# Attention phase: causal masking of the row-maximum pass moved from the tensor engine to the vector engine, with new mask and scratch buffers and a shallower output ring

A Trainium2 kernel in raw Bass, reviewed for correctness before it was run.

## The reference

~~~python
import numpy as np
import jax
import jax.numpy as jnp
def _softmax(x, axis=-1):
    return jax.nn.softmax(x, axis=axis)
def _gelu(x):
    return jax.nn.gelu(x, approximate=True)
def _silu(x):
    return jax.nn.silu(x)
def _sigmoid(x):
    return jax.nn.sigmoid(x)
def _layernorm(x, axis=-1, eps=1e-05):
    m = jnp.mean(x, axis=axis, keepdims=True)
    v = jnp.var(x, axis=axis, keepdims=True)
    return (x - m) / jnp.sqrt(v + eps)
def _scatter_add(tgt, idx, src, axis=0):
    return tgt.at[idx].add(src)
def _segment_sum(src, seg, n):
    return jax.ops.segment_sum(src, seg, n)
kernel_name = 'mk_flamingo_gated_d2_seqx_r2_9564f7'
def setup_inputs(seed: int=0):
    np.random.seed(seed)
    _w = jnp.asarray
    def _rec_inputs():
        import jax
        import jax.numpy as jnp
        _rk = jax.random.key(seed)
        x = -0.0002928 + 1 * jax.random.normal(jax.random.fold_in(_rk, 1), (2, 1024, 512), jnp.float32)
        _lenS = 1024 - jax.random.randint(jax.random.fold_in(_rk, 7), (2,), 0, max(1, 1024 // 4) + 1, jnp.int32)
        _lenS2 = 2048 - jax.random.randint(jax.random.fold_in(_rk, 8), (2,), 0, max(1, 2048 // 4) + 1, jnp.int32)
        _ctx_512P = jax.random.normal(jax.random.fold_in(_rk, 11), (2, 16, 256), jnp.float32)
        _ctx_512c = jax.random.dirichlet(jax.random.fold_in(_rk, 511), 0.3 * jnp.ones((16,), jnp.float32), (2, 2048))
        _ctx_512t = jnp.einsum('bsk,bkd->bsd', _ctx_512c, _ctx_512P)
        _ctx_512t = _ctx_512t * jax.lax.rsqrt(jnp.mean(jnp.square(_ctx_512t)) + 1e-12) * 0.953939
        ctx_512 = 0.00222621 + 0.99962 * (_ctx_512t + 0.3 * jax.random.normal(jax.random.fold_in(_rk, 611), (2, 2048, 256), jnp.float32))
        _g = jax.random.normal(jax.random.fold_in(_rk, 9001), (2, 2), jnp.float32)
        _g = jnp.sign(_g) * jnp.maximum(jnp.abs(_g), 1.0) + (_g == 0) * 1.0
        g_xattn = _g[0]
        g_ffn = _g[1]
        return (x, ctx_512, g_xattn, g_ffn)
    x, ctx_512, g_xattn, g_ffn = _rec_inputs()
    def _L0_xattn_setup():
        import jax, jax.numpy as jnp
        import numpy as np
        B, T, TC, C, CC, H = (2, 1024, 256, 512, 256, 16)
        D = C // H
        def _heads(t):
            b, l, _ = t.shape
            return t.reshape(b, l, H, D).transpose(0, 2, 1, 3)
        key = jax.random.key(seed)
        ks = jax.random.split(key, 18)
        w = lambda k, i, o: jax.random.normal(k, (i, o), jnp.float32) / np.sqrt(i).astype(np.float32)
        return {'x': jax.random.normal(ks[0], (B, T, C), jnp.float32), 'cross_input': jax.random.normal(ks[1], (B, TC, CC), jnp.float32), 'Wk': w(ks[2], C, C), 'bk': jnp.zeros((C,), jnp.float32), 'Wq': w(ks[3], C, C), 'bq': jnp.zeros((C,), jnp.float32), 'Wv': w(ks[4], C, C), 'bv': jnp.zeros((C,), jnp.float32), 'Wck': w(ks[5], CC, C), 'bck': jnp.zeros((C,), jnp.float32), 'Wcq': w(ks[6], C, C), 'bcq': jnp.zeros((C,), jnp.float32), 'Wcv': w(ks[7], CC, C), 'bcv': jnp.zeros((C,), jnp.float32), 'Wp': w(ks[8], C, C), 'bp': jnp.zeros((C,), jnp.float32)}
    _L0_xattn_all = _L0_xattn_setup()
    _L0_xattn_in = {k: v for k, v in _L0_xattn_all.items() if k in ('Wk', 'bk', 'Wq', 'bq', 'Wv', 'bv', 'Wck', 'bck', 'Wcq', 'bcq', 'Wcv', 'bcv', 'Wp', 'bp')}
    del _L0_xattn_all
    def _L0_ffn_setup():
        import jax, jax.numpy as jnp
        import numpy as np
        CAPACITY_FACTOR = 1.0
        key = jax.random.key(seed)
        ks = jax.random.split(key, 5)
        B, S, D, E, F = (2, 1024, 512, 8, 2048)
        x = jax.random.normal(ks[0], (B, S, D), dtype=jnp.float32)
        Ws = jax.random.normal(ks[1], (D, E), dtype=jnp.float32) * (1.0 / np.sqrt(D))
        bs = jnp.zeros((E,), dtype=jnp.float32)
        W1 = jax.random.normal(ks[2], (E, D, F), dtype=jnp.float32) * (1.0 / np.sqrt(D))
        b1 = jnp.zeros((E, F), dtype=jnp.float32)
        W2 = jax.random.normal(ks[3], (E, F, D), dtype=jnp.float32) * (1.0 / np.sqrt(F))
        b2 = jnp.zeros((E, D), dtype=jnp.float32)
        return {'x': x, 'Ws': Ws, 'bs': bs, 'W1': W1, 'b1': b1, 'W2': W2, 'b2': b2}
    _L0_ffn_all = _L0_ffn_setup()
    _L0_ffn_in = {k: v for k, v in _L0_ffn_all.items() if k in ('Ws', 'bs', 'W1', 'b1', 'W2', 'b2')}
    del _L0_ffn_all
    def _L1_xattn_setup():
        import jax, jax.numpy as jnp
        import numpy as np
        HEADS = 16
        D_MODEL = 512
        IMG_MODEL = 256
        D_K = D_MODEL // HEADS
        key = jax.random.key(seed)
        ks = jax.random.split(key, 12)
        B, LQ, LKV = (8, 1024, 512)
        s_dm = 1.0 / np.sqrt(D_MODEL)
        s_im = 1.0 / np.sqrt(IMG_MODEL)
        return {'q': jax.random.normal(ks[0], (B, LQ, D_MODEL), jnp.float32), 'k': jax.random.normal(ks[1], (B, LKV, IMG_MODEL), jnp.float32), 'v': jax.random.normal(ks[2], (B, LKV, IMG_MODEL), jnp.float32), 'Wq': jax.random.normal(ks[3], (D_MODEL, D_MODEL), jnp.float32) * s_dm, 'bq': jnp.zeros((D_MODEL,), jnp.float32), 'Wk': jax.random.normal(ks[4], (IMG_MODEL, D_MODEL), jnp.float32) * s_im, 'bk': jnp.zeros((D_MODEL,), jnp.float32), 'Wv': jax.random.normal(ks[5], (IMG_MODEL, D_MODEL), jnp.float32) * s_im, 'bv': jnp.zeros((D_MODEL,), jnp.float32), 'Wo': jax.random.normal(ks[6], (D_MODEL, D_MODEL), jnp.float32) * s_dm, 'bo': jnp.zeros((D_MODEL,), jnp.float32)}
    _L1_xattn_all = _L1_xattn_setup()
    _L1_xattn_in = {k: v for k, v in _L1_xattn_all.items() if k in ('Wq', 'bq', 'Wk', 'bk', 'Wv', 'bv', 'Wo', 'bo')}
    del _L1_xattn_all
    def _L1_ffn_setup():
        import jax, jax.numpy as jnp
        import numpy as np
        from math import ceil
        CAPACITY_FACTOR = 2.0
        MIN_CAPACITY = 4
        key = jax.random.key(seed)
        ks = jax.random.split(key, 4)
        B, S, D, Di, E = (4, 1024, 512, 2048, 8)
        x = jax.random.normal(ks[0], (B, S, D), dtype=jnp.float32)
        Wr = jax.random.normal(ks[1], (D, E), dtype=jnp.float32) * D ** (-0.5)
        W1 = jax.random.normal(ks[2], (E, D, Di), dtype=jnp.float32) * D ** (-0.5)
        b1 = jnp.zeros((E, Di), dtype=jnp.float32)
        W2 = jax.random.normal(ks[3], (E, Di, D), dtype=jnp.float32) * Di ** (-0.5)
        b2 = jnp.zeros((E, D), dtype=jnp.float32)
        return {'x': x, 'Wr': Wr, 'W1': W1, 'b1': b1, 'W2': W2, 'b2': b2}
    _L1_ffn_all = _L1_ffn_setup()
    _L1_ffn_in = {k: v for k, v in _L1_ffn_all.items() if k in ('Wr', 'W1', 'b1', 'W2', 'b2')}
    del _L1_ffn_all
    return {'x': x, 'ctx_512': ctx_512, 'g_xattn': g_xattn, 'g_ffn': g_ffn, 'L0_xattn_Wk': _L0_xattn_in['Wk'], 'L0_xattn_bk': _L0_xattn_in['bk'], 'L0_xattn_Wq': _L0_xattn_in['Wq'], 'L0_xattn_bq': _L0_xattn_in['bq'], 'L0_xattn_Wv': _L0_xattn_in['Wv'], 'L0_xattn_bv': _L0_xattn_in['bv'], 'L0_xattn_Wck': _L0_xattn_in['Wck'], 'L0_xattn_bck': _L0_xattn_in['bck'], 'L0_xattn_Wcq': _L0_xattn_in['Wcq'], 'L0_xattn_bcq': _L0_xattn_in['bcq'], 'L0_xattn_Wcv': _L0_xattn_in['Wcv'], 'L0_xattn_bcv': _L0_xattn_in['bcv'], 'L0_xattn_Wp': _L0_xattn_in['Wp'], 'L0_xattn_bp': _L0_xattn_in['bp'], 'L0_ffn_Ws': _L0_ffn_in['Ws'], 'L0_ffn_bs': _L0_ffn_in['bs'], 'L0_ffn_W1': _L0_ffn_in['W1'], 'L0_ffn_b1': _L0_ffn_in['b1'], 'L0_ffn_W2': _L0_ffn_in['W2'], 'L0_ffn_b2': _L0_ffn_in['b2'], 'L1_xattn_Wq': _L1_xattn_in['Wq'], 'L1_xattn_bq': _L1_xattn_in['bq'], 'L1_xattn_Wk': _L1_xattn_in['Wk'], 'L1_xattn_bk': _L1_xattn_in['bk'], 'L1_xattn_Wv': _L1_xattn_in['Wv'], 'L1_xattn_bv': _L1_xattn_in['bv'], 'L1_xattn_Wo': _L1_xattn_in['Wo'], 'L1_xattn_bo': _L1_xattn_in['bo'], 'L1_ffn_Wr': _L1_ffn_in['Wr'], 'L1_ffn_W1': _L1_ffn_in['W1'], 'L1_ffn_b1': _L1_ffn_in['b1'], 'L1_ffn_W2': _L1_ffn_in['W2'], 'L1_ffn_b2': _L1_ffn_in['b2']}
def reference(x, ctx_512, g_xattn, g_ffn, L0_xattn_Wk, L0_xattn_bk, L0_xattn_Wq, L0_xattn_bq, L0_xattn_Wv, L0_xattn_bv, L0_xattn_Wck, L0_xattn_bck, L0_xattn_Wcq, L0_xattn_bcq, L0_xattn_Wcv, L0_xattn_bcv, L0_xattn_Wp, L0_xattn_bp, L0_ffn_Ws, L0_ffn_bs, L0_ffn_W1, L0_ffn_b1, L0_ffn_W2, L0_ffn_b2, L1_xattn_Wq, L1_xattn_bq, L1_xattn_Wk, L1_xattn_bk, L1_xattn_Wv, L1_xattn_bv, L1_xattn_Wo, L1_xattn_bo, L1_ffn_Wr, L1_ffn_W1, L1_ffn_b1, L1_ffn_W2, L1_ffn_b2):
    import jax
    import jax.numpy as jnp
    def _L0_xattn_ref(x, cross_input, Wk, bk, Wq, bq, Wv, bv, Wck, bck, Wcq, bcq, Wcv, bcv, Wp, bp):
        import jax, jax.numpy as jnp
        import numpy as np
        B, T, TC, C, CC, H = (2, 1024, 256, 512, 256, 16)
        D = C // H
        def _heads(t):
            b, l, _ = t.shape
            return t.reshape(b, l, H, D).transpose(0, 2, 1, 3)
        scale = np.float32(1.0 / np.sqrt(D))
        q = _heads(x @ Wq + bq)
        k = _heads(x @ Wk + bk)
        v = _heads(x @ Wv + bv)
        att = jnp.einsum('bhqd,bhkd->bhqk', q, k) * scale
        causal = jnp.tril(jnp.ones((T, T), bool))
        att = jnp.where(causal[None, None], att, -jnp.inf)
        y = jnp.einsum('bhqk,bhkd->bhqd', jax.nn.softmax(att, axis=-1), v)
        qc = _heads(x @ Wcq + bcq)
        kc = _heads(cross_input @ Wck + bck)
        vc = _heads(cross_input @ Wcv + bcv)
        attc = jnp.einsum('bhqd,bhkd->bhqk', qc, kc) * scale
        y = y + jnp.einsum('bhqk,bhkd->bhqd', jax.nn.softmax(attc, axis=-1), vc)
        y = y.transpose(0, 2, 1, 3).reshape(x.shape[0], T, C)
        return y @ Wp + bp
    def _L0_ffn_ref(x, Ws, bs, W1, b1, W2, b2):
        import jax, jax.numpy as jnp
        import numpy as np
        CAPACITY_FACTOR = 1.0
        B, S, D = x.shape
        E = Ws.shape[1]
        N = B * S
        k = int(CAPACITY_FACTOR * N / E)
        xf = x.reshape(N, D)
        route_prob = jax.nn.softmax(xf @ Ws + bs, axis=-1).T
        route_vals, routes = jax.lax.top_k(route_prob, k)
        xin = xf[routes]
        h = jax.nn.gelu(jnp.einsum('ekd,edf->ekf', xin, W1) + b1[:, None, :])
        out = jnp.einsum('ekf,efd->ekd', h, W2) + b2[:, None, :]
        out = out * route_vals[..., None]
        final = jnp.zeros((N, D), dtype=x.dtype).at[routes.reshape(-1)].add(out.reshape(-1, D))
        return final.reshape(B, S, D)
    def _L1_xattn_ref(q, k, v, Wq, bq, Wk, bk, Wv, bv, Wo, bo):
        import jax, jax.numpy as jnp
        import numpy as np
        HEADS = 16
        D_MODEL = 512
        IMG_MODEL = 256
        D_K = D_MODEL // HEADS
        B, LQ, _ = q.shape
        LKV = k.shape[1]
        qh = (q @ Wq + bq).reshape(B, LQ, HEADS, D_K).transpose(0, 2, 1, 3)
        kh = (k @ Wk + bk).reshape(B, LKV, HEADS, D_K).transpose(0, 2, 1, 3)
        vh = (v @ Wv + bv).reshape(B, LKV, HEADS, D_K).transpose(0, 2, 1, 3)
        scale = 1.0 / np.sqrt(D_K)
        scores = jnp.einsum('bhqd,bhkd->bhqk', qh, kh) * scale
        attn = jax.nn.softmax(scores, axis=-1)
        out = jnp.einsum('bhqk,bhkd->bhqd', attn, vh)
        concat = out.transpose(0, 2, 1, 3).reshape(B, LQ, D_MODEL)
        return concat @ Wo + bo
    def _L1_ffn_ref(x, Wr, W1, b1, W2, b2):
        import jax, jax.numpy as jnp
        import numpy as np
        from math import ceil
        CAPACITY_FACTOR = 2.0
        MIN_CAPACITY = 4
        B, S, D = x.shape
        E = Wr.shape[1]
        N = B * S
        k = max(MIN_CAPACITY, ceil(N * CAPACITY_FACTOR / E))
        xt = x.reshape(N, D)
        scores = jax.nn.softmax(xt @ Wr, axis=-1)
        G, idx = jax.lax.top_k(scores.T, k)
        X_in = xt[idx]
        h = jax.nn.gelu(jnp.einsum('ekd,edh->ekh', X_in, W1) + b1[:, None, :], approximate=False)
        X_e = jnp.einsum('ekh,ehd->ekd', h, W2) + b2[:, None, :]
        contrib = (G[..., None] * X_e).reshape(E * k, D)
        out = jnp.zeros((N, D), dtype=x.dtype).at[idx.reshape(-1)].add(contrib)
        return out.reshape(B, S, D)
    x = x + jnp.tanh(g_xattn[0]) * _L0_xattn_ref(_layernorm(x, axis=-1), ctx_512, L0_xattn_Wk, L0_xattn_bk, L0_xattn_Wq, L0_xattn_bq, L0_xattn_Wv, L0_xattn_bv, L0_xattn_Wck, L0_xattn_bck, L0_xattn_Wcq, L0_xattn_bcq, L0_xattn_Wcv, L0_xattn_bcv, L0_xattn_Wp, L0_xattn_bp)
    x = x + jnp.tanh(g_ffn[0]) * _L0_ffn_ref(_layernorm(x, axis=-1), L0_ffn_Ws, L0_ffn_bs, L0_ffn_W1, L0_ffn_b1, L0_ffn_W2, L0_ffn_b2)
    x = x + jnp.tanh(g_xattn[1]) * _L1_xattn_ref(_layernorm(x, axis=-1), ctx_512, ctx_512, L1_xattn_Wq, L1_xattn_bq, L1_xattn_Wk, L1_xattn_bk, L1_xattn_Wv, L1_xattn_bv, L1_xattn_Wo, L1_xattn_bo)
    x = x + jnp.tanh(g_ffn[1]) * _L1_ffn_ref(_layernorm(x, axis=-1), L1_ffn_Wr, L1_ffn_W1, L1_ffn_b1, L1_ffn_W2, L1_ffn_b2)
    return x
_drawn_inputs = setup_inputs
def setup_inputs(seed=0):
    import zlib
    import numpy as np
    out = dict(_drawn_inputs(seed))
    spreads = {'g_ffn': (-1.0, 0.6),
     'L0_xattn_bk': (0.0, 0.8),
     'L0_xattn_bq': (0.0, 0.46),
     'L0_xattn_bv': (0.0, 0.1),
     'L0_xattn_bck': (0.0, 0.8),
     'L0_xattn_bcq': (0.0, 0.316),
     'L0_xattn_bcv': (0.0, 0.1),
     'L0_xattn_bp': (0.0, 0.1),
     'L0_ffn_bs': (0.0, 0.353),
     'L0_ffn_b1': (0.0, 0.379),
     'L0_ffn_b2': (0.0, 0.27),
     'L1_xattn_bq': (0.0, 0.353),
     'L1_xattn_bk': (0.0, 0.8),
     'L1_xattn_bv': (0.0, 0.1),
     'L1_xattn_bo': (0.0, 0.1),
     'L1_ffn_b1': (0.0, 0.413),
     'L1_ffn_b2': (0.0, 0.29)}
    factors = {}
    for name, (base, spread) in spreads.items():
        noise = np.random.default_rng([zlib.crc32(name.encode()), seed]).standard_normal(out[name].shape)
        drawn = base * np.exp(spread * noise) if base else spread * noise
        out[name] = jnp.asarray(drawn.astype(out[name].dtype))
    for name, factor in factors.items():
        out[name] = (out[name] * factor).astype(out[name].dtype)
    return out
~~~

## The kernel before

This version passed the check below.

Parts that the change does not touch are left out, as marked.

~~~python
from contextlib import ExitStack
import concourse.bass as bass
import numpy as np
from concourse import mybir
F32 = mybir.dt.float32
F32R = mybir.dt.float32r
BF16 = mybir.dt.bfloat16
FP16 = mybir.dt.float16
I32 = mybir.dt.int32
ALU = mybir.AluOpType
ACT = mybir.ActivationFunctionType
AX = mybir.AxisListType
P = 128
B, T, D = 2, 1024, 512
TC, CC = 2048, 256
HEADS, HD = 16, 32
GH = P // HD
NG = HEADS // GH
UNITS = B * NG
BLK = 512
N = B * T
NTILE = N // P
E, F = 8, 2048
FT = F // P
SCALE = float(np.float32(1.0 / np.sqrt(HD)))
EPS = 1e-5
LOW = -1e30
DMA = 16
class Phase:
# ... lines 30 to 42 left out
    def sb(self, name, shape, dtype=F32):
        return self.stack.enter_context(self.nc.sbuf_tensor(f"{self.name}_{name}", shape, dtype))
    def ps(self, name, shape=(P, BLK), dtype=F32):
        return self.stack.enter_context(self.nc.psum_tensor(f"{self.name}_{name}", list(shape), dtype))
    def sem(self, name):
        self.sems.append(self.stack.enter_context(self.nc.semaphore(f"{self.name}_{name}")))
# ... lines 49 to 97 left out
def project(nc, name, c, src, tokens, width, norm, rows_out, cols_out):
    C, NT, J = width // P, BLK // P, tokens // BLK
    units = 4 * (len(rows_out) + len(cols_out))
    n_rows = 4 * len(rows_out)
    RING = 4
    PAIRS = B * J // 2
    NORM_AT = 2 if units > 4 else 0
    TURN_AT = max(units // 2, 3)
    with Phase(nc, name) as ph:
# ... lines 107 to 139 left out
        with nc.Block() as block:
            @block.sync
            def _(sp):
# ... lines 143 to 153 left out
                with sp.Fori(0, B) as b:
                    with sp.Fori(0, J) as j:
                        i = b * J + j
                        for k in range(units):
                            sp.wait_ge(evacuated, i * units + (RING + k + 1))
                            s = k % RING
                            if k < n_rows:
                                dst = rows_out[k // 4][2]
                                for half, part in ((0, high), (1, lowp)):
                                    sp.dma_start(dst[bass.ds(b * NG + k % 4, 1), :, half, bass.ds(j * BLK, BLK)]
                                                 .rearrange("u p n -> (u p) n"),
                                                 part[:, s, :].bitcast(F32)).then_inc(stored[s], DMA)
                            else:
                                n, t = (k - n_rows) // 4, k % 4
# ... lines 168 to 218 left out
            def _(act):
                def deviation(i):
                    if norm:
                        act.wait_ge(var_ready, i + 1)
                        act.activation(std[:, :], mv[:, :, 1], ACT.Sqrt, bias=c["eps"][:, :]).then_inc(std_ready, 1)
                def turned_high(i, par, first=False):
                    for ch in range(C):
                        act.wait_ge(turned, i * C + (ch + 1))
# ... lines 227 to 242 left out
                for n in range(units // 4):
                    act.wait_ge(raw_in[n % 2], DMA * (n // 2 + 1))
                    act.activation(wH[n][:, :, :], raw[:, n % 2, :, :], ACT.Copy).then_inc(w_high, 1)
                    if n == 0:
                        turned_high(0, 0, True)
                act.wait_ge(biases, DMA * (units // 4))
                loop(act, body)
            @block.vector
            def _(dve):
                dve.sem_inc(evacuated, RING)
                dve.sem_inc(xT_ready, 2)
                links = 2 if norm else 0
                def prepare(i, first=False):
                    dve.wait_ge(x_in, i * DMA + DMA)
                    if norm:
# ... lines 258 to 285 left out
                def body(i, par, last):
                    rows = 0
                    for k in range(units):
# ... lines 289 to 293 left out
                        if k < n_rows:
                            rows += 1
                            dve.wait_ge(split_high, i * n_rows + rows)
                            dve.scalar_tensor_tensor(out=lowp[:, s, :], in0=bank[s][:, :],
                                                     scalar=br[:, k // 4, k % 4:k % 4 + 1],
                                                     in1=high[:, s, :].bitcast(F32), op0=ALU.add,
                                                     op1=ALU.subtract).then_inc(evacuated, 1)
                        else:
                            dve.wait_ge(product, i * units + (k + 2))
                            dve.wait_ge(stored[s], i * (DMA * whole[s]) + (DMA * before[k] + 1))
                            dve.tensor_tensor(vout[:, s, :], bank[s][:, :], bc[:, (k - n_rows) // 4, :],
                                              ALU.add).then_inc(evacuated, 1)
                prepare(0, True)
                for n in range(units // 4):
                    dve.wait_ge(w_high, n + 1)
# ... lines 309 to 314 left out
QB = 256
STEP = 2
LEAD = 4
BUFS, TOPS, ROWS_DEEP = 2, 4, 10
# ... lines 319 to 322 left out
class Job:
    def __init__(self, unit, u, qb, first):
        self.unit, self.u, self.qb, self.first = unit, u, qb, first
        if unit.causal:
            d = 2 * qb
            self.blocks = [(kb, 0, False) for kb in range(d)] + [(d, 0, True), (d + 1, P, True)]
        else:
            self.blocks = [(kb, 0, False) for kb in range(unit.keys // P)]
        self.steps = len(self.blocks) // STEP
        self.last = first + self.steps - 1
        self.groups = []
        for t in range(QB // P):
            n = (qb * (QB // P) + t + 1) * P if unit.causal else unit.keys
            self.parts = -(-n // BLK)
            for part in range(self.parts):
                cols = min(BLK, n - part * BLK)
                self.groups.append((t, part, cols, unit.causal and part == self.parts - 1))
        whole = [kb for kb, n0, masked in self.blocks if not masked]
        self.pooled = whole if unit.causal else [kb for kb in whole[:-3] if kb < 4 or kb == 7 or kb % 2 == 0]
    def adds(self, step=None):
        below = [kb for kb in self.pooled if step is None or kb < step * STEP]
        return max(0, len(below) - 1)
class Plan:
    def __init__(self, units):
# ... lines 347 to 353 left out
        self.first_of = [min(j.first for j in self.jobs if j.u == u) for u in range(len(units))]
        self.last_of = [max(j.last for j in self.jobs if j.u == u) for u in range(len(units))]
        self.groups = [(j, g) for j, job in enumerate(self.jobs) for g in range(len(job.groups))]
        self.groups_before = [sum(len(x.groups) for x in self.jobs[:j]) for j in range(len(self.jobs) + 1)]
        self.groups_at = {m: [] for m in range(-1, n)}
        self.turn_at = {m: [] for m in range(-1, n)}
        self.max_at, self.turns, self.unit_max_at = [], [], []
        due = [self.jobs[j].first - LEAD for j, _ in self.groups]
        done = 0
        while done < len(due) and due[done] <= 0:
            self.place(done, -1)
            done += 1
        for m in range(n):
            need, k = 0, 0
            for g in range(done, len(due)):
                k += 1
                if due[g] - m > 24:
                    break
                need = max(need, -(-k // (due[g] - m + 1)))
            cols = 0
            while done < len(due) and self.free(done, m):
                j, g = self.groups[done]
                cols += self.jobs[j].groups[g][2]
                if need <= len(self.groups_at[m]) > 0 and cols > BLK:
                    break
                self.place(done, m)
# ... lines 380 to 392 left out
        for u in range(1, len(units)):
# ... lines 394 to 397 left out
            for piece in range(2):
                if u >= BUFS:
                    self.flat_at.setdefault(max(self.unit_max_at[u - BUFS], 0) + 1 + piece, []).append((u, piece))
        self.unit_groups = [max(self.groups_before[j + 1] for j, x in enumerate(self.jobs) if x.u == u)
                            for u in range(len(units))]
    def free(self, k, m):
        j = self.groups[k][0]
        job = self.jobs[j]
        if job.u >= BUFS and (len(self.unit_max_at) <= job.u - BUFS or m < self.unit_max_at[job.u - BUFS] + 5):
            return False
        if j >= ROWS_DEEP and m <= self.jobs[j - ROWS_DEEP].last:
            return False
        return j < TOPS or m > self.turns[j - TOPS]
    def place(self, k, m):
        self.groups_at[m].append(k)
        j = self.groups[k][0]
        if k + 1 < self.groups_before[j + 1]:
            return
        turn = -1 if m < 0 else m + 2
        if self.jobs[j].u >= BUFS:
            turn = max(turn, self.last_of[self.jobs[j].u - BUFS] + 2)
        assert turn < self.jobs[j].first
        self.turn_at[turn].append(j)
        self.turns.append(turn)
        self.max_at.append(m)
        if j + 1 == len(self.jobs) or self.jobs[j + 1].u > self.jobs[j].u:
            self.unit_max_at.append(m)
    def adds(self, m):
        done = sum(x.adds() for x in self.jobs if x.last < m)
        return done + sum(x.adds(m - x.first) for x in self.jobs if x.first < m <= x.last)
    def ends(self, m):
        j = self.job_of[m]
        return j if self.jobs[j].last == m else None
def attention(nc, name, c, units):
    plan = Plan(units)
    jobs, N_STEPS, N_JOBS = plan.jobs, plan.steps, len(plan.jobs)
    KEYS = max(u.keys for u in units)
    RING, SC, DEEP = 3, 3, 6
    ROWS = GH * QB // P
    with Phase(nc, name) as ph:
        KS = [ph.sb(f"keys{b}", [P, GH, KEYS], F32R) for b in range(BUFS)]
        QS = [ph.sb(f"queries{b}", [P, GH, T], F32R) for b in range(BUFS)]
        VS = [ph.sb(f"values{b}", [P, KEYS // P, P]) for b in range(BUFS)]
        KN = [ph.sb(f"keysn{b}", [P, KEYS], F32R) for b in range(BUFS)]
        QN = [ph.sb(f"queriesn{b}", [P, T], F32R) for b in range(BUFS)]
        probs = ph.sb("probs", [P, RING, STEP, GH, QB])
        psums = ph.sb("psums", [P, 2, GH, QB])
        parts = [ph.sb(f"parts{d}", [P, GH, QB // P, KEYS // BLK]) for d in range(ROWS_DEEP)]
        top = ph.sb("top", [P, TOPS, ROWS])
        topT = ph.sb("topT", [ROWS, TOPS, P], F32R)
        both = [ph.sb(f"both{d}", [P, 2, QB]) for d in range(DEEP)]
        inv = [ph.sb(f"inv{d}", [P, QB]) for d in range(DEEP)]
        y = [ph.sb(f"y{d}", [P, QB]) for d in range(DEEP)]
        low = ph.ps("low", (P, SC + 1, BLK))
        mx = ph.ps("mx", (P, GH, BLK))
        sc, acc = low[:, 0:SC, :], low[:, SC, :].rearrange("p (a q) -> p a q", q=QB)
        LEADS = len(plan.groups_at[-1])
        (scored, exped, valued, max_ready, max_read, top_ready, job_done, drained, normed, added,
         ones_set) = (ph.sem(x) for x in ("scored", "exped", "valued", "max_ready", "max_read", "top_ready",
                                          "job_done", "drained", "normed", "added", "ones_set"))
        flat_in = [ph.sem(f"flat_in{b}") for b in range(BUFS)]
        stack_in = [ph.sem(f"stack_in{b}") for b in range(BUFS)]
        row_set = [ph.sem(f"row_set{d}") for d in range(ROWS_DEEP)]
        inverted = [ph.sem(f"inverted{d}") for d in range(DEEP)]
        y_out = [ph.sem(f"y_out{d}") for d in range(DEEP)]
        FLAT, STACK, ROW, PIECES = 2, 11, QB // P, 4
        def load_flat(sp, u, piece):
            unit, b = units[u], u % BUFS
            if piece == 0:
                sp.dma_start(KN[b][:, 0:unit.keys].bitcast(F32), unit.k_src[unit.row, :, 0, :]).then_inc(flat_in[b], DMA)
            else:
                sp.dma_start(QN[b][:, :].bitcast(F32), unit.q_src[unit.row, :, 0, :]).then_inc(flat_in[b], DMA)
        def load_stack(sp, u, piece):
            unit, b = units[u], u % BUFS
            n = unit.keys // 2
            if piece < 6:
                row, k0 = piece // 2, piece % 2 * n
                half = (0, 1, 0)[row]
                sp.dma_start(KS[b][row * HD:(row + 1) * HD, :, k0:k0 + n].bitcast(F32),
                             unit.k_src[unit.row, :, half, k0:k0 + n].rearrange("(h d) n -> d h n", d=HD)
                             ).then_inc(stack_in[b], DMA)
            elif piece < 9:
                row = piece - 6
                half = (0, 0, 1)[row]
                sp.dma_start(QS[b][row * HD:(row + 1) * HD, :, :].bitcast(F32),
                             unit.q_src[unit.row, :, half, :].rearrange("(h d) n -> d h n", d=HD)
                             ).then_inc(stack_in[b], DMA)
            else:
                k0 = (piece - 9) * n
                sp.dma_start(VS[b][:, k0 // P:(k0 + n) // P, :],
                             unit.v_src[unit.row, k0:k0 + n, :].rearrange("(t p) f -> p t f", p=P)
                             ).then_inc(stack_in[b], DMA)
        with nc.Block() as block:
            @block.sync
            def _(sp):
                def store(j):
                    d, job = j % DEEP, jobs[j]
                    sp.wait_ge(normed, j + 1)
                    sp.dma_start(job.unit.y_dst[job.unit.row, :, job.qb * QB:(job.qb + 1) * QB], y[d][:, :]
                                 ).then_inc(y_out[d], DMA)
# ... lines 498 to 505 left out
                for m in range(N_STEPS + 8):
# ... lines 507 to 512 left out
                    for u, piece in plan.stack_at.get(m, ()):
                        if m:
                            sp.wait_ge(valued, m)
                        load_stack(sp, u, piece)
                for d in range(DEEP):
                    sp.wait_ge(y_out[d], DMA * len(range(d, N_JOBS, DEEP)))
            @block.gpsimd
            def _(pool):
# ... lines 521 to 523 left out
                def normalize(j):
                    d = j % DEEP
                    pool.wait_ge(inverted[d], PIECES * (j // DEEP + 1))
                    if j >= DEEP:
                        pool.wait_ge(y_out[d], DMA * (j // DEEP))
                    pool.tensor_tensor(y[d][:, :], both[d][:, 0, :], inv[d][:, :], ALU.mult).then_inc(normed, 1)
                for m in range(N_STEPS + 8):
# ... lines 531 to 534 left out
                    j = plan.job_of[m]
                    job, s = jobs[j], m - jobs[j].first
                    here = [kb for kb in job.pooled if kb // STEP == s]
                    k = plan.adds(m)
                    ps = psums[:, j % 2, :, :]
                    for kb in here:
                        at = probs[:, m % RING, kb % STEP, :, :]
                        if kb == job.pooled[0]:
                            continue
                        pool.wait_ge(exped, plan.item[m, 2 * (kb % STEP) + 1] + 1)
                        if kb == job.pooled[1]:
                            if j >= 2:
                                pool.wait_ge(job_done, j - 1)
                            pool.tensor_tensor(ps, probs[:, m % RING, 0, :, :], at, ALU.add).then_inc(added, 1)
                        else:
                            pool.wait_ge(added, k)
                            pool.tensor_tensor(ps, ps, at, ALU.add).then_inc(added, 1)
                        k += 1
            @block.tensor
            def _(pe):
                def maxima(k):
                    j, g = plan.groups[k]
                    job, (t, part, cols, masked) = jobs[j], jobs[j].groups[g]
                    b = job.u % BUFS
                    if job.qb == 0 and g == 0:
                        pe.wait_ge(flat_in[b], FLAT * DMA * (job.u // BUFS + 1))
                    room = low if k < LEADS and k % 2 else mx
                    if 1 < k < LEADS:
                        pe.wait_ge(max_read, k - 1)
                    elif k >= LEADS:
                        pe.wait_ge(max_read, k)
                    q0 = (job.qb * (QB // P) + t) * P
                    for h in range(GH):
                        rows_h = slice(h * HD, (h + 1) * HD)
                        mm = pe.matmul(room[:, h, 0:cols], QN[b][rows_h, q0:q0 + P],
                                       KN[b][rows_h, part * BLK:part * BLK + cols], start=True, stop=True)
                    if masked:
                        for h in range(GH):
                            mm = pe.matmul(room[:, h, cols - P:cols], c["identr"][:, :], c["maskq"][:, :],
                                           start=False, stop=True, skip_group_check=True)
                    mm.then_inc(max_ready, 1)
                def turn(j):
                    item = plan.turn_item[j]
                    pe.wait_ge(top_ready, j + 1)
                    if item >= SC:
                        pe.wait_ge(exped, item - SC + 1)
                    pe.transpose(sc[0:ROWS, item % SC, 0:P], top[:, j % TOPS, :], c["ident"][:, :]).then_inc(scored, 1)
                def scores(m, i):
                    j, item = plan.job_of[m], plan.item[m, i]
                    job = jobs[j]
                    b = job.u % BUFS
                    if m == job.first and i == 0:
                        if job.qb == 0:
                            pe.wait_ge(ones_set, min(job.u + 1, BUFS))
                            pe.wait_ge(stack_in[b], STACK * DMA * (job.u // BUFS + 1))
                        pe.wait_ge(row_set[j % ROWS_DEEP], ROW * DMA * (j // ROWS_DEEP + 1))
                    if item >= SC:
                        pe.wait_ge(exped, item - SC + 1)
                    kb, n0, masked = job.blocks[(m - job.first) * STEP + i // 2]
                    for half in range(2):
                        h = 2 * (i % 2) + half
                        out = sc[:, item % SC, half * QB:(half + 1) * QB]
                        mm = pe.matmul(out[:, n0:], KS[b][0:3 * HD + 1, h, kb * P:(kb + 1) * P],
                                       QS[b][0:3 * HD + 1, h, job.qb * QB + n0:(job.qb + 1) * QB], start=True, stop=True)
                        if masked:
                            mm = pe.matmul(out[:, n0:n0 + P], c["identr"][:, :], c["maskk"][:, :],
                                           start=False, stop=True, skip_group_check=True)
                    mm.then_inc(scored, 1)
                def values(m):
                    j = plan.job_of[m]
                    job = jobs[j]
                    b = job.u % BUFS
                    pe.wait_ge(exped, plan.item[m, 3] + 1)
                    if m == job.first and j:
                        pe.wait_ge(drained, j)
                    here = job.blocks[(m - job.first) * STEP:(m - job.first + 1) * STEP]
                    for i, (kb, n0, _) in enumerate(here):
                        for h in range(GH):
                            mm = pe.matmul(acc[h * HD:(h + 1) * HD, 0, n0:], VS[b][:, kb, h * HD:(h + 1) * HD],
                                           probs[:, m % RING, i, h, n0:], start=kb == 0,
                                           stop=kb == len(job.blocks) - 1, skip_group_check=True)
                    for i, (kb, n0, _) in enumerate(here):
                        if kb in job.pooled:
                            continue
                        for h in range(GH):
                            mm = pe.matmul(acc[h * HD:(h + 1) * HD, 1, n0:], c["onesf"][:, 0:HD],
                                           probs[:, m % RING, i, h, n0:], start=False, stop=False,
                                           skip_group_check=True)
                    mm.then_inc(valued, 1)
                    if m == job.last:
                        if job.pooled:
                            pe.wait_ge(added, plan.adds(m + 1))
                            for h in range(GH):
                                mm = pe.matmul(acc[h * HD:(h + 1) * HD, 1, :], c["onesf"][:, 0:HD],
                                               psums[:, j % 2, h, :], start=False, stop=True, skip_group_check=True)
                            mm.then_inc(job_done, 1)
                        else:
                            pe.wait_ge(valued, m + 1)
                            pe.sem_inc(job_done, 1)
                for k in plan.groups_at[-1]:
                    maxima(k)
                pe.wait_ge(max_read, LEADS)
                for j in plan.turn_at[-1]:
                    turn(j)
# ... lines 639 to 652 left out
            def _(act):
                def turned(j):
                    item = plan.turn_item[j]
                    act.wait_ge(scored, item + 1)
                    if j >= TOPS:
                        act.wait_ge(row_set[(j - TOPS) % ROWS_DEEP], ROW * DMA * ((j - TOPS) // ROWS_DEEP + 1))
                    act.activation(topT[:, j % TOPS, :], sc[0:ROWS, item % SC, 0:P], ACT.Copy, scale=-1.0
                                   ).then_inc(exped, 1)
                def set_row(j):
# ... lines 662 to 666 left out
                    for t in range(QB // P):
                        act.dma_start(QS[job.u % BUFS][3 * HD:3 * HD + 1, :, q0 + t * P:q0 + (t + 1) * P].bitcast(F32),
                                      topT[t * GH:(t + 1) * GH, j % TOPS, :].bitcast(F32)
                                      ).then_inc(row_set[j % ROWS_DEEP], DMA)
                def exponent(m, i):
                    job, item = jobs[plan.job_of[m]], plan.item[m, i]
                    _, n0, _ = job.blocks[(m - job.first) * STEP + i // 2]
                    if m >= RING and i == 0:
                        act.wait_ge(valued, m - RING + 1)
                        if plan.adds(m - RING + 1):
                            act.wait_ge(added, plan.adds(m - RING + 1))
                    act.wait_ge(scored, item + 1)
                    heads = slice(2 * (i % 2), 2 * (i % 2) + 2)
                    act.activation(probs[:, m % RING, i // 2, heads, n0:],
                                   sc[:, item % SC, :].rearrange("p (h q) -> p h q", q=QB)[:, :, n0:],
                                   ACT.Exp, scale=SCALE).then_inc(exped, 1)
                def drain(j):
                    d = j % DEEP
                    act.wait_ge(job_done, j + 1)
                    if j >= DEEP:
                        act.wait_ge(normed, j - DEEP + 1)
                    act.activation(both[d][:, :, :], acc[:, :, :], ACT.Copy).then_inc(drained, 1)
                for j in plan.turn_at[-1]:
                    turned(j)
                for j in plan.turn_at[-1]:
                    set_row(j)
                for m in range(N_STEPS + 1):
                    if m < N_STEPS:
                        for i in range(3):
                            exponent(m, i)
                    if m and plan.ends(m - 1) is not None:
                        drain(plan.ends(m - 1))
                    if m < N_STEPS:
                        for j in plan.turn_at[m]:
                            turned(j)
                        exponent(m, 3)
                        for j in plan.turn_at[m]:
                            set_row(j)
            @block.vector
            def _(dve):
                def reduce(k):
                    j, g = plan.groups[k]
                    t, part, cols, _ = jobs[j].groups[g]
                    dve.wait_ge(max_ready, k + 1)
                    room = low if k < LEADS and k % 2 else mx
                    dve.tensor_reduce(parts[j % ROWS_DEEP][:, :, t, part], room[:, :, 0:cols], AX.X, ALU.max
                                      ).then_inc(max_read, 1)
                    if g == len(jobs[j].groups) - 1:
                        dve.wait_ge(max_read, k + 1)
                        if j >= TOPS:
                            dve.wait_ge(exped, plan.turn_item[j - TOPS] + 1)
                        dve.tensor_reduce(top[:, j % TOPS, :].rearrange("p (t h) -> p h t", h=GH),
                                          parts[j % ROWS_DEEP][:, :, :, 0:jobs[j].parts], AX.X, ALU.max
                                          ).then_inc(top_ready, 1)
                def invert(j, piece):
                    d = j % DEEP
                    if piece == 0:
                        dve.wait_ge(drained, j + 1)
                        if j >= DEEP:
                            dve.wait_ge(normed, j - DEEP + 1)
                    q0 = piece * QB // PIECES
                    dve.reciprocal(inv[d][:, q0:q0 + QB // PIECES], both[d][:, 1, q0:q0 + QB // PIECES]
                                   ).then_inc(inverted[d], 1)
                for k in plan.groups_at[-1]:
                    reduce(k)
                for m in range(N_STEPS + 6):
                    if m < N_STEPS:
                        for k in plan.groups_at[m]:
                            reduce(k)
                    for piece in range(PIECES):
                        if 0 <= m - 2 - piece < N_STEPS and plan.ends(m - 2 - piece) is not None:
                            invert(plan.ends(m - 2 - piece), piece)
def out_stage(nc, name, c, yT, w_out, b_out, gate, res, dst, xn_dst, w_router, b_router, logits):
    C, NT, J = D // P, BLK // P, T // BLK
    with Phase(nc, name) as ph:
        wo = ph.sb("wo", [P, C, D])
        bo = ph.sb("bo", [P, D])
        wr = ph.sb("wr", [P, C, E])
        br = ph.sb("br", [P, E])
        yin = [ph.sb(f"yin{n}", [P, C, BLK]) for n in range(len(yT))]
        yt = ph.sb("yt", [P, C, BLK]) if len(yT) > 1 else yin[0]
        y_ready = ph.sem("y_ready")
        xres = ph.sb("xres", [P, NT, D])
        xnew = ph.sb("xnew", [P, NT, D])
        tmp = ph.sb("tmp", [P, NT, D])
        xn = ph.sb("xn", [P, NT, D])
        xT = ph.sb("xT", [P, C, BLK])
        stats = ph.sb("stats", [P, NT, 6])
        mv = ph.sb("mv", [P, NT, 2])
        std = ph.sb("std", [P, NT])
        rstd = ph.sb("rstd", [P, NT])
        bank = [ph.ps(f"bank{n}") for n in range(4)]
        turn = [ph.ps(f"turn{n}") for n in range(2)]
        lg = ph.ps("lg", (P, NT, E))
        (weights, y_in, res_in, used, product, sum_ready, stats_ready, var_ready, std_ready, rstd_ready, xn_ready,
         turned, xT_ready, routed, copied, x_stored, xn_stored, cleared) = (
            ph.sem(x) for x in ("weights", "y_in", "res_in", "used", "product", "sum_ready", "stats_ready",
                                "var_ready", "std_ready", "rstd_ready", "xn_ready", "turned", "xT_ready", "routed",
                                "copied", "x_stored", "xn_stored", "cleared"))
        banks_read = ph.sem("banks_read")
        n_weights = 4 if b_router is not None else 3
        BLOCKS = B * J
        with nc.Block() as block:
# ... lines 770 to 800 left out
            def _(pe):
                pe.wait_ge(weights, DMA * n_weights)
                def products(i, first=False):
                    if len(yT) > 1:
                        pe.wait_ge(y_ready, i + 1)
# ... lines 806 to 814 left out
                def scores(i):
# ... lines 816 to 828 left out
                    mm.then_inc(routed, 1)
                products(0, True)
                with pe.Fori(1, BLOCKS) as i:
                    products(i)
# ... lines 833 to 840 left out
            def _(dve):
# ... lines 842 to 846 left out
                dve.wait_ge(weights, DMA * n_weights)
                def add_heads(i, first=False):
                    if len(yT) > 1:
                        dve.wait_ge(y_in, i * (len(yT) * DMA) + len(yT) * DMA)
                        if not first:
                            dve.wait_ge(product, i * NT)
                        dve.tensor_tensor(yt[:, :, :], yin[0][:, :, :], yin[1][:, :, :], ALU.add
                                          ).then_inc(y_ready, 1)
                def add_bias(i):
                    for t in range(NT):
                        dve.wait_ge(product, i * NT + t + 1)
                        op = dve.tensor_tensor(tmp[:, t, :], bank[t][:, :], bo[:, :], ALU.add)
                    op.then_inc(banks_read, 1)
                def residual_and_norm(i, first=False):
                    dve.wait_ge(banks_read, i + 1)
                    dve.wait_ge(res_in, i * DMA + DMA)
                    if not first:
                        dve.wait_ge(x_stored, i * DMA)
                    dve.scalar_tensor_tensor(out=xnew[:, :, :], in0=tmp[:, :, :], scalar=gate, in1=xres[:, :, :],
                                             op0=ALU.mult, op1=ALU.add).then_inc(sum_ready, 1)
                    dve.wait_ge(sum_ready, i + 1)
                    for t in range(NT):
# ... lines 869 to 884 left out
                def copy_turned(i):
# ... lines 886 to 889 left out
                    dve.tensor_tensor(logits[:, bass.ds(i * NT - NT, NT), :], lg[:, :, :],
                                      br[:, :].unsqueeze(1).to_broadcast([P, NT, E]), ALU.add).then_inc(copied, 1)
                add_heads(0, True)
                add_bias(0)
                add_heads(1)
                residual_and_norm(0, True)
                with dve.Fori(1, BLOCKS - 1) as i:
                    add_bias(i)
# ... lines 898 to 905 left out
def route(nc, name, c, logits, k, gate, index, weight):
    ST = k // P
    NV = 5
    ROUNDS = 15
    with Phase(nc, name) as ph:
# ... lines 911 to 934 left out
        chain, counted, summed, expd, hot_ready, hot_used, numbered, max_off = (
            ph.sem(x) for x in ("chain", "counted", "summed", "expd", "hot_ready", "hot_used", "numbered", "max_off"))
        def over_tokens(tile):
            return tile.unsqueeze(1).to_broadcast([P, NTILE, E])
        def over_experts(tile):
            return tile.unsqueeze(2).to_broadcast([P, NTILE, E])
        with nc.Block() as block:
# ... lines 942 to 951 left out
            def _(pe):
# ... lines 953 to 958 left out
                pe.wait_ge(counted, ROUNDS + 1)
                pe.matmul(tot[:, 0, :], c["onesb"][:, :], count[:, 0, :], start=True, stop=True).then_inc(summed, 1)
                for n in range(2):
                    pe.wait_ge(counted, ROUNDS + 2 + n)
# ... lines 963 to 973 left out
            def _(dve):
# ... lines 975 to 1006 left out
                with nc.allow_low_precision("small whole numbers"):
                    dve.tensor_reduce(count[:, 0, :], ge[:, :, :].rearrange("p t e -> p e t"),
                                      AX.X, ALU.add).then_inc(counted, 1)
                dve.wait_ge(summed, ROUNDS + 1)
                link(dve.tensor_scalar(need[:, :], tot[:, 0, :], -1.0, float(k), ALU.mult, ALU.add))
# ... lines 1012 to 1052 left out
def experts(nc, name, c, xn, acc, index, weight, k, w1, b1, w2, b2, gelu):
    ST, C = k // P, D // P
    UP = 2 if ST > 2 else 4
    PART = 4
    HALF = FT // PART
    CHUNKS = 2 * HALF
    RING, GF = 4, 2 * BLK // k
    AHEAD = RING - 1
    TURNS = {HALF + 1: range(0, C // 2), HALF + 2: range(C // 2, C)}
    with Phase(nc, name) as ph:
# ... lines 1063 to 1097 left out
        with nc.Block() as block:
# ... lines 1099 to 1117 left out
            def _(pool):
                pool.sem_inc(added, 1)
                def gather(e, first=False):
                    if not first:
                        pool.wait_ge(turned, e * C)
# ... lines 1123 to 1128 left out
                def body(e, last):
                    if not last:
                        gather(e + 1)
                    for st in range(ST):
                        pool.wait_ge(y_ready, e * ST + (st + 1))
                        pool.sem_inc(asked, 1)
                        pool.indirect_dma_start(acc, bass.IndirectOffsetOnAxis(ap=idx_out[:, st:st + 1], axis=0),
                                                yo[:, st, :], None, compute_op=ALU.add).then_inc(scattered, DMA)
                        pool.wait_ge(scattered, e * (ST * DMA) + (st + 1) * DMA)
                        pool.sem_inc(added, 1)
# ... lines 1139 to 1190 left out
            def _(act):
# ... lines 1192 to 1194 left out
                def split_high(e, m):
# ... lines 1196 to 1202 left out
                    act.activation(wH[:, m % RING, :], raw[:, m % RING, :], ACT.Copy).then_inc(high_made, 1)
                def turned_high(e, chs=range(C), first=False):
                    for ch in chs:
                        act.wait_ge(turned, e * C + (ch + 1))
# ... lines 1207 to 1229 left out
            def _(dve):
# ... lines 1231 to 1233 left out
                dve.sem_inc(h_ready, GF)
                def take_index(e, first=False):
                    if not first:
                        dve.wait_ge(gathered, e * (ST * DMA))
# ... lines 1238 to 1283 left out
def program(nc, x, ctx_512, g_xattn, g_ffn, L0_xattn_Wk, L0_xattn_bk, L0_xattn_Wq, L0_xattn_bq, L0_xattn_Wv,
# ... lines 1285 to 1291 left out
    def scratch(name, *shape):
        return nc.dram_tensor(name, shape, F32).ap()
# ... lines 1294 to 1328 left out
INPUTS = ['x', 'ctx_512', 'g_xattn', 'g_ffn', 'L0_xattn_Wk', 'L0_xattn_bk', 'L0_xattn_Wq', 'L0_xattn_bq',
# ... lines 1330 to 1334 left out
def kernel(**inputs):
# ... lines 1336 to 1341 left out
    for name in INPUTS:
        a = _np.ascontiguousarray(inputs[name])
        arrays[f"in_{name}_dram"] = a
        args.append(nc.dram_tensor(f"in_{name}_dram", a.shape, _mybir.dt.from_np(a.dtype),
                                   kind="ExternalInput").ap())
    args.append(nc.dram_tensor("out_0_dram", (B, T, D), _mybir.dt.float32, kind="ExternalOutput").ap())
# ... lines 1348 to 1351 left out
~~~

## The change

The row-maximum pass used to add the causal mask with four extra identity matmuls for each diagonal group. This version drops those matmuls. The vector engine adds a prepared mask row, `fence`, while it takes the maximum, with one fused `tensor_tensor_reduce` per head writing the sum to `fenced` and the maximum to `parts`. The output ring `DEEP` goes from 6 to 5 to make room for the new buffers, and the tensor engine is left with less work per causal job.

~~~diff
--- before.py
+++ after.py
@@ -431,9 +431,9 @@
 def attention(nc, name, c, units):
     plan = Plan(units)
     jobs, N_STEPS, N_JOBS = plan.jobs, plan.steps, len(plan.jobs)
     KEYS = max(u.keys for u in units)
-    RING, SC, DEEP = 3, 3, 6
+    RING, SC, DEEP = 3, 3, 5
     ROWS = GH * QB // P
     with Phase(nc, name) as ph:
         KS = [ph.sb(f"keys{b}", [P, GH, KEYS], F32R) for b in range(BUFS)]
         QS = [ph.sb(f"queries{b}", [P, GH, T], F32R) for b in range(BUFS)]
@@ -447,8 +447,10 @@
         topT = ph.sb("topT", [ROWS, TOPS, P], F32R)
         both = [ph.sb(f"both{d}", [P, 2, QB]) for d in range(DEEP)]
         inv = [ph.sb(f"inv{d}", [P, QB]) for d in range(DEEP)]
         y = [ph.sb(f"y{d}", [P, QB]) for d in range(DEEP)]
+        fence = ph.sb("fence", [P, BLK])
+        fenced = ph.sb("fenced", [P, GH, BLK])
         low = ph.ps("low", (P, SC + 1, BLK))
         mx = ph.ps("mx", (P, GH, BLK))
         sc, acc = low[:, 0:SC, :], low[:, SC, :].rearrange("p (a q) -> p a q", q=QB)
         LEADS = len(plan.groups_at[-1])
@@ -457,8 +459,9 @@
                                           "job_done", "drained", "normed", "added", "ones_set"))
         flat_in = [ph.sem(f"flat_in{b}") for b in range(BUFS)]
         stack_in = [ph.sem(f"stack_in{b}") for b in range(BUFS)]
         row_set = [ph.sem(f"row_set{d}") for d in range(ROWS_DEEP)]
+        fence_set = ph.sem("fence_set")
         inverted = [ph.sem(f"inverted{d}") for d in range(DEEP)]
         y_out = [ph.sem(f"y_out{d}") for d in range(DEEP)]
         FLAT, STACK, ROW, PIECES = 2, 11, QB // P, 4
         def load_flat(sp, u, piece):
@@ -567,12 +570,8 @@
                     for h in range(GH):
                         rows_h = slice(h * HD, (h + 1) * HD)
                         mm = pe.matmul(room[:, h, 0:cols], QN[b][rows_h, q0:q0 + P],
                                        KN[b][rows_h, part * BLK:part * BLK + cols], start=True, stop=True)
-                    if masked:
-                        for h in range(GH):
-                            mm = pe.matmul(room[:, h, cols - P:cols], c["identr"][:, :], c["maskq"][:, :],
-                                           start=False, stop=True, skip_group_check=True)
                     mm.then_inc(max_ready, 1)
                 def turn(j):
                     item = plan.turn_item[j]
                     pe.wait_ge(top_ready, j + 1)
@@ -705,13 +704,20 @@
             @block.vector
             def _(dve):
                 def reduce(k):
                     j, g = plan.groups[k]
-                    t, part, cols, _ = jobs[j].groups[g]
+                    t, part, cols, masked = jobs[j].groups[g]
                     dve.wait_ge(max_ready, k + 1)
                     room = low if k < LEADS and k % 2 else mx
-                    dve.tensor_reduce(parts[j % ROWS_DEEP][:, :, t, part], room[:, :, 0:cols], AX.X, ALU.max
-                                      ).then_inc(max_read, 1)
+                    if masked:
+                        for h in range(GH):
+                            op = dve.tensor_tensor_reduce(fenced[:, h, 0:cols], room[:, h, 0:cols], fence[:, BLK - cols:],
+                                                          1.0, LOW, ALU.add, ALU.max,
+                                                          parts[j % ROWS_DEEP][:, h, t, part:part + 1])
+                        op.then_inc(max_read, 1)
+                    else:
+                        dve.tensor_reduce(parts[j % ROWS_DEEP][:, :, t, part], room[:, :, 0:cols], AX.X, ALU.max
+                                          ).then_inc(max_read, 1)
                     if g == len(jobs[j].groups) - 1:
                         dve.wait_ge(max_read, k + 1)
                         if j >= TOPS:
                             dve.wait_ge(exped, plan.turn_item[j - TOPS] + 1)
@@ -726,8 +732,11 @@
                             dve.wait_ge(normed, j - DEEP + 1)
                     q0 = piece * QB // PIECES
                     dve.reciprocal(inv[d][:, q0:q0 + QB // PIECES], both[d][:, 1, q0:q0 + QB // PIECES]
                                    ).then_inc(inverted[d], 1)
+                dve.memset(fence[:, 0:BLK - P], 0.0).then_inc(fence_set, 1)
+                dve.tensor_copy(fence[:, BLK - P:], c["maskq"][:, :].bitcast(F32)).then_inc(fence_set, 1)
+                dve.wait_ge(fence_set, 2)
                 for k in plan.groups_at[-1]:
                     reduce(k)
                 for m in range(N_STEPS + 6):
                     if m < N_STEPS:
~~~

## The check

The check is the build for the chip, then a run in the instruction-level simulator with its race detector on. The run must end, and the outputs must be finite and agree with the reference within bounds. The ways it can end:

A. it passes
B. a data race: two accesses to the same memory (SBUF, PSUM or DRAM) that nothing orders, a PSUM bank conflict among them
C. a semaphore race: a wait that different increments can meet, or an increment or clear that is not ordered with a wait and can change what the wait sees
D. deadlock or hang: instructions wait on each other for ever, whether the build finds the cycle, the simulator stops, or the run times out
E. NaN or inf turns up in an output or on the way
F. wrong values: finite, but they differ from the reference by more than the check allows
G. a read of memory that was never written or still holds another tile's data, or an access out of bounds
H. the build refuses the kernel: no space, an operand or instruction that the hardware rules do not allow, or a check of the builder such as low-precision accumulation
I. the chip stops the program with an error

## The review, before the run

**Space.** Per partition, in KiB:
- Large buffers: KS 64, QS 32, VS 16, KN 16, QN 8, probs 24, psums 8.
- Small buffers: parts, top and topT about 3.4.
- The DEEP ring: 4 per slot, so 20 at `DEEP = 5`.
- New: `fence` 2 and `fenced` 8.

The sum is about 201.4 of roughly 208 usable (Trainium skill, SBUF page). The shared constants should fit in the rest.

**DEEP = 5.** `both`, `inv`, `y`, `inverted`, `y_out` and the closing `range(d, N_JOBS, DEEP)` all use the same modulus. `drain(j)` waits for `normed >= j-4`. Causal jobs take 1, 2, 3 and 4 steps, so ends five jobs apart lie at least 11 steps apart. The inversion of a job finishes 5 steps after its end, and the pool loop runs only 8 steps past the last one. No cycle appears.

**fence.** The memset covers columns 0:384 and the copy covers 384:512. Each increments `fence_set`, and `dve.wait_ge(fence_set, 2)` precedes every read. `fence[:, BLK - cols:]` puts the mask on the last 128 columns for cols = 128, 256, 384 and 512, where the old matmul added it. `identr.T @ maskq` equals `maskq`, so orientation is kept.

**max_ready / max_read.** There is still one increment per group. `max_read` sits on the fourth op only. `add_bias` already relies on the last op of a series (`op.then_inc(banks_read, 1)`), so in-order completion is accepted. `top` is reduced after `dve.wait_ge(max_read, k + 1)`, which covers `parts`.

**PSUM.** Each fused op reads one bank of `room`, with only one PSUM input. The tensor engine refills a room only after the matching `max_read`. Removing the `start=False` matmuls leaves complete groups.

**Numerics.** The seed is `LOW`, the scale is 1.0 and the sum is fp32 and finite. The maximum serves only as a softmax shift.

**Builder.** The positional order `1.0, LOW, ALU.add, ALU.max, parts` cannot be confirmed from the visible code. It is a smaller risk.

**fenced, the least trusted place.** It has one slot per head and no rotation between groups. Nothing reads it, but each masked group overwrites it.
- For `k >= LEADS`, `pe.wait_ge(max_read, k)` precedes `maxima(k)`, and the vector engine then waits for `max_ready >= k+1`. Group k's writes are ordered after group k-1's.
- For lead groups the wait is `if 1 < k < LEADS: pe.wait_ge(max_read, k - 1)`, and k = 1 has none. The rooms alternate between `mx` and `low`, so group k is ordered only after group k-2.

Suppose a causal unit comes first, the natural order for self-attention. Job 0 then has k = 0 (t=0, cols 128) and k = 1 (t=1, cols 256), both masked. Group 0 writes `fenced[:, h, 0:128]` and group 1 writes `fenced[:, h, 0:256]`.

Between them the vector engine executes only `dve.wait_ge(max_ready, 2)`, which `maxima(1)` satisfies without any vector-engine result. The self-wait on `max_read` comes only at a job's last group, which k = 0 is not. k = 2 and 3 (cols 384 and 512) repeat the pattern. k = 5 and 7 are ordered by `max_read >= 6`.

The old `tensor_reduce` wrote distinct `parts` columns and had no such overlap. These are two unsynchronised writes from one queue to the same bytes. In hardware the later write should land last, so values would survive. A detector that demands a completed earlier access would still report them.

The code elsewhere waits on its own engine's semaphores, and `fenced` was given `GH` slots so that heads do not collide. That suggests such overlaps count. Two things remain open: the order of the units, which is not shown, and whether same-engine write-after-write is exempt. A `dve.wait_ge(max_read, k)` before a masked group would close it.

Chances: A 0.36, B 0.43, C 0.01, D 0.02, E 0.01, F 0.03, G 0.01, H 0.12, I 0.01.

Forecast: B

## The result

The version failed with a data race.

~~~text
RaceCondition: Single-core race (core 0)
WRITE(attn0_fenced) without proper synchronization with prior op WRITE(attn0_fenced) which is DVE instruction #293, but this WRITE is only synchronized with DVE instructions through #292.
Prior Instruction I-19761 : DVE TENSOR_TENSOR_REDUCE_ADD_MAX wait:S[attn0_max_ready]>=1 out=[dt.float32@attn0_fenced_set:[[2048, 128], [1, 128]], dt.float32@attn0_parts0_set:[[32, 128], [1, 1]]] in=[dt.float32@attn0_mx_set:[[2048, 128], [1, 128]], dt.float32@attn0_fence_set+384:[[512, 128], [1, 128]], -1000000000000000000000000000000, 1] isa_opcode=174 verify=True op_name=TENSOR_TENSOR_REDUCE_ADD_MAX rd1_en=True subdim=0 shape=CustomDveShape.TTSS imm2=0.0 row=1 perf_max=0 stateful=False 
Current Instruction I-19766 : DVE TENSOR_TENSOR_REDUCE_ADD_MAX wait:S[attn0_max_ready]>=2 out=[dt.float32@attn0_fenced_set:[[2048, 128], [1, 256]], dt.float32@attn0_parts0_set+4:[[32, 128], [1, 1]]] in=[dt.float32@attn0_low_set:[[2048, 128], [1, 256]], dt.float32@attn0_fence_set+256:[[512, 128], [1, 256]], -1000000000000000000000000000000, 1] isa_opcode=174 verify=True op_name=TENSOR_TENSOR_REDUCE_ADD_MAX rd1_en=True subdim=0 shape=CustomDveShape.TTSS imm2=0.0 row=1 perf_max=0 stateful=False 
~~~

## The repair

A later version passed the same check. Against the failing version:

~~~diff
--- before.py
+++ after.py
@@ -703,18 +703,20 @@
                             set_row(j)
             @block.vector
             def _(dve):
                 def reduce(k):
                     j, g = plan.groups[k]
                     t, part, cols, masked = jobs[j].groups[g]
                     dve.wait_ge(max_ready, k + 1)
                     room = low if k < LEADS and k % 2 else mx
                     if masked:
+                        if k:
+                            dve.wait_ge(max_read, k)
                         for h in range(GH):
                             op = dve.tensor_tensor_reduce(fenced[:, h, 0:cols], room[:, h, 0:cols], fence[:, BLK - cols:],
                                                           1.0, LOW, ALU.add, ALU.max,
                                                           parts[j % ROWS_DEEP][:, h, t, part:part + 1])
                         op.then_inc(max_read, 1)
                     else:
                         dve.tensor_reduce(parts[j % ROWS_DEEP][:, :, t, part], room[:, :, 0:cols], AX.X, ALU.max
                                           ).then_inc(max_read, 1)
                     if g == len(jobs[j].groups) - 1:
~~~

## Why

**The fault.** `fenced = ph.sb("fenced", [P, GH, BLK])` has one slot per head. Each masked group writes it again from column 0: `dve.tensor_tensor_reduce(fenced[:, h, 0:cols], ...)`. Between groups 0 and 1 nothing on the vector engine waits for the earlier group's write to complete.

**Reading the message.**
- The prior op waits for `attn0_max_ready]>=1`, reads `mx` and writes 128 columns at offset 0 of `fenced`. That is group k = 0, head 0 (t = 0, cols = 128).
- The current op waits for `attn0_max_ready]>=2`, reads `low` and writes 256 columns at the same offset. That is k = 1, head 0. Its `parts0` offset of 4 is t = 1, because `parts` holds `KEYS // BLK` = 4 columns per t.
- The two writes overlap in columns 0:128 of every partition.
- Reading `low` at k = 1 requires `k < LEADS and k % 2`, so `LEADS` is above 1.

**Why nothing orders them.**
- The only new wait before group 1 is `dve.wait_ge(max_ready, k + 1)`, here 2. The tensor engine meets it from `maxima(1)`.
- `maxima(1)` waits for no vector result. `if 1 < k < LEADS` is false for k = 1, `elif k >= LEADS` is false as well, and the `flat_in` wait applies only when `g == 0`.
- The vector engine's wait on its own progress, `dve.wait_ge(max_read, k + 1)`, runs only after a job's last group, and k = 0 is not one.

Group 1 is therefore ordered only after the instructions before group 0. The tool states this as #293 being unsynchronised when only #292 and earlier are covered. `dve.wait_ge(fence_set, 2)` is the wait that plausibly supplies that coverage.

The old code had no such overlap. `dve.tensor_reduce` wrote only `parts`, at a different (t, part) column for each group of a job. The weak ordering among the lead groups was already there, and the shared scratch exposed it.

**The repair.** It adds `if k:` and `dve.wait_ge(max_read, k)` before the four masked ops. `max_read` rises once per group, so a value of k means groups 0 to k-1 have finished with `fenced`. The increment sits on the fourth head's op, and the check accepted it as covering the earlier heads. The wait adds no deadlock, since those increments come from earlier vector instructions and do not depend on this one.

The wait is a real ordering and does not merely silence the check. The bytes it protects are never read, though, so the values should not depend on it. For `k >= LEADS` it repeats what `pe.wait_ge(max_read, k)` already carries through `max_ready`. The repair changes nothing else: `DEEP = 5`, the `fence` setup, the operand order and the removed mask matmuls all stay and passed.

**Not settled.** The tool stopped at the first pair, so later pairs such as k = 2 and 3 went unreported. The cost of the added wait is not shown. Giving consecutive masked groups alternate `fenced` slots is another possible shape, but SBUF space is tight and it was not run.

## On a chip

Probably only the checker objects: by the code, nothing reads `fenced`, and the maxima go to separate `parts` columns, so either order of the two writes leaves the result unchanged. The Trainium skill's VectorE page measures stale data for an unsynchronised same-engine read after write. Nothing shown measures two unsynchronised vector-engine writes to the same bytes, and the failing version was not run on a chip.

## The review in hindsight

The review was right on the letter and on the pair of writes. The deciding step was to split the groups at `LEADS` and see that k = 1 has no tensor-engine wait: "Between them the vector engine executes only `dve.wait_ge(max_ready, 2)`, which `maxima(1)` satisfies without any vector-engine result." It added that the wait on `max_read` comes only at a job's last group, and it named the repair's wait in advance.

Two points it left open were closed by the run. A causal unit does come first, and a same-engine write after write on the vector engine is not exempt from the detector.

One sentence rests on nothing shown: "In hardware the later write should land last." The safer ground was the one stated earlier in the same section, that nothing reads `fenced`.

## What to carry to other kernels

When a fused instruction must write a full-size output that nobody needs, treat that scratch tile as a real buffer: list its writers and find a completed wait or an explicit drain between each two that write the same bytes. Program order on one engine did not satisfy the race detector for two writes to the same bytes. Check the first trips of a loop separately, because prologue waits such as `if 1 < k < LEADS` can be weaker than the steady-state wait that orders the rest.
